# A change to a kernel

A Trainium2 kernel in Tile for eight cores. Each change is traced through the code before it is run; then its result is given, and at the end why.

## The inputs

From the reference program:

~~~python
kernel_name = 'mk_xattn_seq_d2_seqx_r4_f786ad'
~~~

The reference program's inputs, by name, type and shape, before any split over the cores:

~~~text
x: bfloat16 [16, 112, 256]
ctx_768: bfloat16 [16, 375, 192]
L0_xattn_Wq1: bfloat16 [256, 1024]
L0_xattn_Wk1: bfloat16 [256, 1024]
L0_xattn_Wv1: bfloat16 [256, 1024]
L0_xattn_Wo1: bfloat16 [1024, 256]
L0_xattn_bo1: bfloat16 [256]
L0_xattn_Wq2: bfloat16 [256, 1024]
L0_xattn_Wk2: bfloat16 [192, 1024]
L0_xattn_Wv2: bfloat16 [192, 1024]
L0_xattn_Wo2: bfloat16 [1024, 256]
L0_xattn_bo2: bfloat16 [256]
L0_xattn_Wp: bfloat16 [256, 2048]
L0_xattn_bp: bfloat16 [2048]
L0_xattn_Wf: bfloat16 [1024, 256]
L0_xattn_bf: bfloat16 [256]
L0_xattn_g1: bfloat16 [256]
L0_xattn_b1: bfloat16 [256]
L0_xattn_g2: bfloat16 [256]
L0_xattn_b2: bfloat16 [256]
L0_xattn_g3: bfloat16 [256]
L0_xattn_b3: bfloat16 [256]
L1_xattn_Wq: bfloat16 [256, 256]
L1_xattn_bq: bfloat16 [256]
L1_xattn_Wk: bfloat16 [192, 256]
L1_xattn_bk: bfloat16 [256]
L1_xattn_Wv: bfloat16 [192, 256]
L1_xattn_bv: bfloat16 [256]
L1_xattn_Wo: bfloat16 [256, 256]
L1_xattn_bo: bfloat16 [256]
L1_xattn_ln_g: bfloat16 [256]
L1_xattn_ln_b: bfloat16 [256]
L1_xattn_W1: bfloat16 [256, 1024]
L1_xattn_b1: bfloat16 [1024]
L1_xattn_W2: bfloat16 [1024, 256]
L1_xattn_b2: bfloat16 [256]
~~~

## The kernel

This version passes the check below.

~~~python
import contextlib
from concourse import bass, mybir
from concourse.masks import make_identity
BF = mybir.dt.bfloat16
F32 = mybir.dt.float32
I32 = mybir.dt.int32
AF = mybir.ActivationFunctionType
OP = mybir.AluOpType
ACT = mybir.EngineType.Activation
POOL = mybir.EngineType.Pool
DVE = mybir.EngineType.DVE
PE = mybir.EngineType.PE
PSUM = bass.MemoryType.PSUM
NB = 2
T = 112
KT = 125
NH = 16
EPS = 1e-5
LO, HI = 1e-25, 1e25
def input_shard_spec():
    ax = ("core_a", "core_b", "hbm")
    return {"x": (ax, None, None), "ctx_768": (ax, None, None)}
def weave(*lists):
    items = []
    for n, l in enumerate(lists):
        for i, f in enumerate(l):
            items.append(((i + 0.5) / len(l), n, i, f))
    for it in sorted(items, key=lambda t: t[:3]):
        it[3]()
def run(*fs):
    for f in fs:
        if isinstance(f, (list, tuple)):
            run(*f)
        else:
            f()
def kernel(tc, ins, outs):
    nc = tc.nc
    out = outs[0]
    W = lambda l, n: ins["L%d_xattn_%s" % (l, n)]
    with contextlib.ExitStack() as es:
        wp = es.enter_context(tc.sbuf_pool(name="w", bufs=1))
        kp = es.enter_context(tc.sbuf_pool(name="work", bufs=2))
        psS = es.enter_context(tc.tile_pool(name="psS", bufs=2, space=PSUM))
        psV = es.enter_context(tc.tile_pool(name="psV", bufs=2, space=PSUM))
        psM = es.enter_context(tc.tile_pool(name="psM", bufs=2, space=PSUM))
        x_bf = wp.tile([T, NB, 256], BF, name="x_bf")
        nc.sync.dma_start(out=x_bf[:], in_=ins["x"].rearrange("b t f -> t b f"))
        ctx = wp.tile([KT, NB, 3, 192], BF, name="ctx")
        nc.sync.dma_start(out=ctx[:], in_=ins["ctx_768"].rearrange("b (k p) f -> p b k f", p=KT))
        rowsA = wp.tile([8, 128], BF, name="rowsA")
        for i, n in enumerate(("g1", "b1", "g2", "b2")):
            nc.sync.dma_start(out=rowsA[2 * i:2 * i + 2, :], in_=W(0, n).rearrange("(c p) -> c p", p=128))
        def loadw(l, n):
            w = W(l, n)
            kk, m = w.shape
            if kk == 192:
                t = wp.tile([128, 2, m], BF, name="w%d%s" % (l, n))
                for f in range(2):
                    nc.sync.dma_start(out=t[:, f, :], in_=w[64 * f:64 * f + 128, :])
                return t
            t = wp.tile([128, kk // 128, m], BF, name="w%d%s" % (l, n))
            nc.sync.dma_start(out=t[:], in_=w.rearrange("(k p) m -> p k m", p=128))
            return t
        wk2 = loadw(0, "Wk2")
        wq1 = loadw(0, "Wq1")
        wk1 = loadw(0, "Wk1")
        wv1 = loadw(0, "Wv1")
        wv2 = loadw(0, "Wv2")
        wo1 = loadw(0, "Wo1")
        wq2 = loadw(0, "Wq2")
        wo2 = loadw(0, "Wo2")
        lwk = loadw(1, "Wk")
        lwv = loadw(1, "Wv")
        wpp = loadw(0, "Wp")
        wf = loadw(0, "Wf")
        lwq = loadw(1, "Wq")
        lwo = loadw(1, "Wo")
        lw1 = loadw(1, "W1")
        lw2 = loadw(1, "W2")
        mhalf = wp.tile([128, 2], F32, name="mhalf")
        nc.vector.memset(mhalf[:], -0.5)
        warm = wp.tile([128, 2], F32, name="warm")
        nc.scalar.activation(warm[:], mhalf[:], AF.Exp)
        ident = wp.tile([128, 128], BF, name="ident")
        make_identity(nc, ident[:])
        mask = wp.tile([128, 2, T], BF, name="mask")
        iot = wp.tile([128, 1], I32, name="iot")
        nc.gpsimd.iota(iot[:], pattern=[[0, 1]], base=0, channel_multiplier=1)
        def make_mask():
            modd_i = wp.tile([128, 1], I32, name="modd_i")
            nc.vector.tensor_scalar(modd_i[:], iot[:], 4, 1, OP.logical_shift_right, OP.bitwise_and)
            modd = wp.tile([128, 1], F32, name="modd")
            nc.vector.tensor_copy(modd[:], modd_i[:])
            nc.vector.memset(mask[:], 1.0)
            nc.vector.tensor_scalar(mask[:, 1, :], mask[:, 1, :], modd[:], None, OP.mult)
            nc.vector.tensor_tensor(out=mask[:, 0, :], in0=mask[:, 0, :], in1=mask[:, 1, :], op=OP.subtract)
        later = [("bp", 0, 16), ("bq", 1, 2), ("bk", 1, 2), ("b1", 1, 8), ("g3", 0, 2), ("b3", 0, 2),
                 ("ln_g", 1, 2), ("ln_b", 1, 2), ("bv", 1, 2)]
        rows = wp.tile([128, 128], BF, name="rows")
        zer = wp.tile([128, 512], BF, name="zer")
        nc.vector.memset(zer[:].bitcast(F32), 0.0)
        nc.vector.memset(rows[:].bitcast(F32), 0.0)
        col = {("g1", 0): 0, ("b1", 0): 2, ("g2", 0): 4, ("b2", 0): 6}
        r = 0
        for n, l, c in later:
            col[(n, l)] = 8 + r
            r += c
        def load_rows():
            for n, l, c in later:
                r = col[(n, l)] - 8
                nc.gpsimd.dma_start(out=rows[r:r + c, :], in_=W(l, n).rearrange("(c p) -> c p", p=128))
        nrow = r
        vcol = wp.tile([128, 8 + nrow], F32, name="vcol")
        def vc(n, l, i):
            c = col[(n, l)] + i
            return vcol[:, c:c + 1]
        def vcolA():
            pt = psM.tile([128, 8], BF, name="mm")
            nc.tensor.transpose(pt[:], rowsA[:], ident[:8, :8])
            nc.vector.tensor_copy(vcol[:, 0:8], pt[:])
        def vcolB():
            pt = psM.tile([128, 128], BF, name="mm")
            nc.tensor.transpose(pt[:], rows[:], ident[:])
            nc.vector.tensor_copy(vcol[:, 8:8 + nrow], pt[:, 0:nrow])
        def bias_mm(ps, n, l, i, cnt, cols, start):
            c = col[(n, l)] + i - 8
            nc.tensor.matmul(ps, rows[:], ident[:, c:c + cnt].unsqueeze(2).broadcast_to([128, cnt, cols]), start=start, stop=False, skip_group_check=True)
        ctxT = wp.tile([128, 2, NB, 384], BF, name="ctxT")
        nc.vector.memset(ctxT[0:64, 1, :, :].rearrange("p b s -> p (b s)").bitcast(F32), 0.0)
        nc.vector.memset(ctxT[:, 0, :, 375:384], 0.0)
        nc.vector.memset(ctxT[64:128, 1, :, 375:384], 0.0)
        k1 = [wp.tile([128, 8, 128], BF, name="k1_%d" % b) for b in range(NB)]
        PB = [wp.tile([128, 3, NH, 128], BF, name="P%d" % b) for b in range(NB)]
        Vs1 = [wp.tile([T, NH, 65], BF, name="Vs1_%d" % b) for b in range(NB)]
        Vs2 = wp.tile([KT, NB, 3, NH, 65], BF, name="Vs2")
        Vs3 = wp.tile([KT, NB, 3, NH, 17], BF, name="Vs3")
        for b in range(NB):
            nc.vector.memset(k1[b][:, :, T:128], 0.0)
            nc.vector.memset(Vs1[b][:, :, 64:65], 1.0)
        for b in range(NB):
            nc.vector.memset(PB[b][:, 0, :, T:128], 0.0)
        for b in range(NB):
            nc.vector.memset(PB[b][:, 1:3, :, T:128].rearrange("p a b c -> p (a b) c"), 0.0)
        nc.vector.memset(Vs2[:, :, :, :, 64:65].rearrange("p a k b c -> p (a k b) c"), 1.0)
        nc.vector.memset(Vs3[:, :, :, :, 16:17].rearrange("p a k b c -> p (a k b) c"), 1.0)
        bc = {}
        def bcasts():
            for l, n in ((0, "bo1"), (0, "bo2"), (0, "bf"), (1, "bo"), (1, "b2")):
                t = wp.tile([T, 256], BF, name="bc%d%s" % (l, n))
                nc.gpsimd.dma_start(out=t[:], in_=W(l, n)[:].unsqueeze(0).broadcast_to([T, 256]))
                bc[(l, n)] = t
        def evac(o, i, eng):
            if eng == "v":
                nc.vector.tensor_copy(o, i)
            else:
                nc.scalar.copy(o, i)
        def ctx_T(b, f):
            pa = psM.tile([128, 3, 128], BF, name="mm")
            for k in range(3):
                nc.tensor.transpose(pa[:, k, :KT], ctx[:, b, k, f * 64:f * 64 + 128], ident[:KT, :KT])
            lo = 64 * f
            evac(ctxT[lo:, f, b, 0:375].rearrange("p (k t) -> p k t", k=3), pa[lo:, :, :KT], "av"[f])
        K2 = wp.tile([128, 8, NB, 384], BF, name="K2")
        K3 = wp.tile([128, 2, NB, 384], BF, name="K3")
        def k_proj2(m, eng):
            ps = psS.tile([128, 2, 512], F32, name="s")
            for f in range(2):
                for b in range(NB):
                    nc.tensor.matmul(ps[:, b, 0:384], wk2[:, f, m * 128:(m + 1) * 128], ctxT[:, f, b, :], start=(f == 0), stop=(f == 1))
            evac(K2[:, m, :, :], ps[:, :, 0:384], eng)
        def k_half2(b, m):
            ps = psM.tile([128, 384], F32, name="mm")
            for f in range(2):
                nc.tensor.matmul(ps[:], wk2[:, f, m * 128:(m + 1) * 128], ctxT[:, f, b, :], start=(f == 0), stop=(f == 1))
            evac(K2[:, m, b, :], ps[:], "v")
        def k_proj3(b, m):
            ps = psM.tile([128, 384], F32, name="mm")
            bias_mm(ps[:].unsqueeze(1), "bk", 1, m, 1, 384, True)
            for f in range(2):
                nc.tensor.matmul(ps[:], lwk[:, f, m * 128:(m + 1) * 128], ctxT[:, f, b, :], start=False, stop=(f == 1), skip_group_check=True)
            evac(K3[:, m, b, :], ps[:], "av"[b])
        def v_half2(b, k, n):
            ps = psM.tile([128, 512], F32, name="mm")
            for f in range(2):
                nc.tensor.matmul(ps[:], ctxT[:, f, b, k * KT:k * KT + 128], wv2[:, f, n * 512:(n + 1) * 512], start=(f == 0), stop=(f == 1))
            evac(Vs2[:, b, k, n * 8:n * 8 + 8, 0:64], ps[:KT, :].rearrange("p (h d) -> p h d", h=8), "v")
        def v_proj2(b, k, eng):
            ps = psS.tile([128, 2, 512], F32, name="s")
            for f in range(2):
                for n in range(2):
                    nc.tensor.matmul(ps[:, n, :], ctxT[:, f, b, k * KT:k * KT + 128], wv2[:, f, n * 512:(n + 1) * 512], start=(f == 0), stop=(f == 1))
            evac(Vs2[:, b, k, :, 0:64], ps[:KT, :, :].rearrange("p n (h d) -> p (n h) d", h=8), eng)
        def v_proj3(b, k, eng):
            ps = psV.tile([128, 256], F32, name="pv")
            for f in range(2):
                nc.tensor.matmul(ps[:], ctxT[:, f, b, k * KT:k * KT + 128], lwv[:, f, :], start=(f == 0), stop=(f == 1))
            evac(Vs3[:, b, k, :, 0:16], ps[:KT, :].rearrange("p (h d) -> p h d", h=NH), eng)
        rdens = wp.tile([T, 3, NB, NH], F32, name="rdens")
        fin = [wp.tile([T, 256], BF, name="fin%d" % b) for b in range(NB)]
        every = [wp.tile([T, 8, 256], BF, name="every%d" % b) for b in range(NB)]
        ones = wp.tile([T, 128], BF, name="ones")
        nc.vector.memset(ones[:], 1.0)
        cnt_i = wp.tile([1, 1], I32, name="cnt_i")
        NR = 3 * NB * NH
        ok = wp.tile([T, NR], BF, name="ok")
        okn = wp.tile([T, NH + 1], BF, name="okn")
        okb = wp.tile([T, 1], BF, name="okb")
        def in_range(dst, c0, c1):
            rd = rdens[:].rearrange("p l b h -> p (l b h)")[:, c0:c1]
            nc.vector.tensor_scalar(dst, rd, LO, None, OP.is_ge)
            nc.vector.scalar_tensor_tensor(dst, rd, HI, dst, OP.is_le, OP.mult)
        def check_dens0():
            in_range(ok[:, 0:NR - NH], 0, NR - NH)
            with nc.allow_low_precision("counts up to 96 are exact in bf16"):
                nc.vector.tensor_reduce(out=okn[:, NH:NH + 1], in_=ok[:, 0:NR - NH], op=OP.add, axis=mybir.AxisListType.X)
        def check_dens():
            in_range(okn[:, 0:NH], NR - NH, NR)
            with nc.allow_low_precision("counts up to 96 are exact in bf16"):
                nc.vector.tensor_reduce(out=okb[:], in_=okn[:], op=OP.add, axis=mybir.AxisListType.X)
            pc = psV.tile([128, 1], F32, name="pv")
            nc.tensor.matmul(pc[:], ones[:], okb[:], start=True, stop=True)
            nc.vector.tensor_copy(cnt_i[:], pc[0:1, :])
        def chain(b, kp, bt, guard=False):
            S = {}
            st = {}
            def ln_stat(src):
                s6 = kp.tile([T, 6], F32, name="st" + bt)
                mv = kp.tile([T, 2], F32, name="mv" + bt)
                rs = kp.tile([T, 1], F32, name="rs" + bt)
                nc.vector.bn_stats(s6[:], src)
                nc.vector.bn_aggr(mv[:], s6[:])
                nc.vector.tensor_scalar_add(mv[:, 1:2], mv[:, 1:2], EPS)
                nc.gpsimd.tensor_tensor(out=rs[:], in0=mv[:, 1:2], in1=mhalf[:T, 0:1], op=OP.pow)
                st["ln"] = (src, mv, rs)
            def ln_norm():
                src, mv, rs = st["ln"]
                st["xn"] = kp.tile([T, 256], BF, name="xn" + bt)
                nc.vector.tensor_scalar(st["xn"][:], src, mv[:, 0:1], rs[:], OP.subtract, OP.mult)
            def transp(xn, g=None, bb=None):
                pt = psM.tile([128, 2, T], BF, name="mm")
                dst = kp.tile([128, 2, T], BF, name="xT" + bt)
                for k in range(2):
                    nc.tensor.transpose(pt[:, k, :], xn[:, k * 128:(k + 1) * 128], ident[:T, :T])
                if g is None:
                    evac(dst[:], pt[:], "v")
                else:
                    for k in range(2):
                        nc.vector.tensor_scalar(dst[:, k, :], pt[:, k, :], vc(g[0], g[1], k), vc(bb[0], bb[1], k), OP.mult, OP.add)
                return dst
            def o_proj(OT, w, nk, res, dst):
                ps = psM.tile([T, 256], F32, name="mm")
                for k in range(nk):
                    st["mm"] = nc.tensor.matmul(ps[:], OT[:, k, :], w[:, k, :], start=(k == 0), stop=(k == nk - 1))
                nc.vector.tensor_tensor(out=dst, in0=ps[:], in1=res, op=OP.add)
                return ps
            def resb(src, bias, tag):
                t = kp.tile([T, 256], F32, name="rb" + tag + bt, bufs=1)
                nc.gpsimd.tensor_tensor(out=t[:], in0=src, in1=bias[:], op=OP.add)
                return t
            P = PB[b]
            def proj_step(w, dst, m, eng):
                def f():
                    ps = psM.tile([128, 4, T], F32, name="mm")
                    xT = st["xT"]
                    for j in range(4):
                        for k in range(2):
                            nc.tensor.matmul(ps[:, j, :], w[:, k, (m + j) * 128:(m + j + 1) * 128], xT[:, k, :], start=(k == 0), stop=(k == 1))
                    evac(dst()[:, m:m + 4, 0:T], ps[:], eng)
                return f
            def row_max(heads):
                mx = kp.tile([T, NH], F32, name="mx" + bt)
                for grp in heads:
                    ps = psS.tile([128, 2, 512], F32, name="s")
                    for h, j, l, r, pos in grp:
                        kw = {"tile_position": pos} if pos else {}
                        n = r.shape[1]
                        nc.tensor.matmul(ps[:T, j, 0:n], l, r, start=True, stop=True, **kw)
                    for h, j, l, r, pos in grp:
                        nc.vector.tensor_reduce(out=mx[:, h:h + 1], in_=ps[:T, j, 0:r.shape[1]], op=OP.max, axis=mybir.AxisListType.X)
                mneg = kp.tile([T, 128], BF, name="mneg" + bt)
                nc.vector.memset(mneg[:], 0.0)
                nc.vector.tensor_scalar(mneg[:, 0:NH], mx[:], -1.0, None, OP.mult)
                pt = psM.tile([128, T], BF, name="mm")
                nc.tensor.transpose(pt[:], mneg[:], ident[:T, :T])
                mT = kp.tile([128, T], BF, name="mT" + bt)
                nc.vector.tensor_copy(mT[:], pt[:])
                st["mT"] = mT
            def sub_max(o, h, stop):
                nc.tensor.matmul(o, ident[:, h:h + 1].broadcast_to([128, 128]), st["mT"][:], start=False, stop=stop, skip_group_check=True)
            def max64(kslice, nk, kt_n):
                def f():
                    kf = lambda m: K2[:, m, b, 0:KT * 3] if kt_n == 3 else k1[b][:, m, 0:T]
                    row_max([[(2 * m + j, j, st["q"][j * 64:(j + 1) * 64, m, :], kf(m)[j * 64:(j + 1) * 64, :], None) for j in range(2)]
                             for m in range(8)])
                return f
            def exp_steps(kslice, nk, kt_n):
                def step(k, hf):
                    def f():
                        qT = st["q"]
                        ps = psS.tile([128, 2, 512], F32, name="s")
                        for i in range(4):
                            m = hf * 4 + i
                            for j in range(2):
                                st["mm"] = nc.tensor.matmul(ps[:, j, i * T:(i + 1) * T], kslice(m, k)[j * 64:(j + 1) * 64, :],
                                                 qT[j * 64:(j + 1) * 64, m, :], start=(i == 0), stop=(i == 3 and not guard), skip_group_check=True)
                        if guard:
                            for i in range(4):
                                for j in range(2):
                                    sub_max(ps[:, j, i * T:(i + 1) * T], 2 * (hf * 4 + i) + j, i == 3)
                        nc.scalar.activation(P[:nk, k, hf * 8:hf * 8 + 8, 0:T].rearrange("p (j i) q -> p j i q", j=2),
                                             ps[:nk, :, 0:4 * T].rearrange("p j (i q) -> p j i q", i=4), AF.Exp, scale=0.125)
                    return f
                return ([max64(kslice, nk, kt_n)] if guard else []) + [step(k, hf) for hf in range(2) for k in range(kt_n)]
            def pv_steps(li, nk, kt_n, V, engs):
                def mm(g):
                    def f():
                        if g == 0:
                            st["OT"] = kp.tile([128, 8, T], BF, name="OT" + bt, bufs=1)
                        pv = psV.tile([128, 4, 65], F32, name="pv")
                        for i in range(4):
                            m, j = 2 * g + i // 2, i % 2
                            slot = (m // 4) * 8 + j * 4 + m % 4
                            for k in range(kt_n):
                                nc.tensor.matmul(pv[:, i, :], P[:nk, k, slot, :], V(k, 2 * m + j), start=(k == 0), stop=(k == kt_n - 1))
                        rc = rdens[:, li, b, g * 4:g * 4 + 4]
                        nc.vector.reciprocal(rc, pv[:T, :, 64])
                        O = kp.tile([T, 4, 64], BF, name="O" + bt)
                        nc.vector.tensor_tensor(out=O[:], in0=pv[:T, :, 0:64], in1=rc.unsqueeze(2).broadcast_to([T, 4, 64]), op=OP.mult)
                        st["O%d" % g] = O
                    return f
                def tr(g):
                    def f():
                        O = st["O%d" % g]
                        pt = psM.tile([128, 2, T], BF, name="mm")
                        for i in range(2):
                            nc.tensor.transpose(pt[:, i, :], O[:, 2 * i:2 * i + 2, :].rearrange("p a d -> p (a d)"), ident[:T, :T])
                        evac(st["OT"][:, g * 2:g * 2 + 2, :], pt[:], engs[g])
                    return f
                return [mm(0), mm(1), tr(0), mm(2), tr(1), mm(3), tr(2), tr(3)]
            def ln1():
                ln_stat(x_bf[:, b, :])
                ln_norm()
            def xt1():
                st["xT"] = transp(st["xn"], ("g1", 0), ("b1", 0))
                st["q"] = kp.tile([128, 8, T], BF, name="q" + bt)
            def v1(n):
                def f():
                    ps = psM.tile([T, 512], F32, name="mm")
                    for k in range(2):
                        nc.tensor.matmul(ps[:], st["xT"][:, k, :], wv1[:, k, n * 512:(n + 1) * 512], start=(k == 0), stop=(k == 1))
                    evac(Vs1[b][:, n * 8:n * 8 + 8, 0:64], ps[:].rearrange("p (h d) -> p h d", h=8), "av"[n])
                return f
            S["ln1"] = [ln1]
            S["xt1"] = [xt1]
            S["qk1"] = [proj_step(wq1, lambda: st["q"], 0, "a"), proj_step(wq1, lambda: st["q"], 4, "v"),
                        proj_step(wk1, lambda: k1[b], 0, "a"), proj_step(wk1, lambda: k1[b], 4, "v")]
            S["v1"] = [v1(0), v1(1)]
            S["exp1"] = exp_steps(lambda m, k: k1[b][:, m, :], T, 1)
            S["pv1"] = pv_steps(0, T, 1, lambda k, h: Vs1[b][:, h, :], "avav")
            def wo_1():
                st["rb"] = resb(x_bf[:, b, :], bc[(0, "bo1")], "1")
                st["x1"] = kp.tile([T, 256], F32, name="x1" + bt, bufs=1)
                o_proj(st["OT"], wo1, 8, st["rb"][:], st["x1"][:])
                ln_stat(st["x1"][:])
            def ln2():
                st["rb"] = resb(st["x1"][:], bc[(0, "bo2")], "2")
                st["xT"] = transp(st["xn"], ("g2", 0), ("b2", 0))
                st["q"] = kp.tile([128, 8, T], BF, name="q" + bt)
            S["wo1"] = [wo_1, ln_norm, ln2]
            S["q2"] = [proj_step(wq2, lambda: st["q"], 0, "a"), proj_step(wq2, lambda: st["q"], 4, "v")]
            S["exp2"] = exp_steps(lambda m, k: K2[:, m, b, k * KT:k * KT + 128], KT, 3)
            S["pv2"] = pv_steps(1, KT, 3, lambda k, h: Vs2[:, b, k, h, :], "vvvv")
            def wo_2():
                st["x2"] = kp.tile([T, 256], F32, name="x2" + bt, bufs=1)
                o_proj(st["OT"], wo2, 8, st["rb"][:], st["x2"][:])
                ln_stat(st["x2"][:])
            def ln3():
                st["rb"] = resb(st["x2"][:], bc[(0, "bf")], "3")
                st["xT"] = transp(st["xn"], ("g3", 0), ("b3", 0))
                st["hT"] = kp.tile([128, 8, T], BF, name="hT" + bt, bufs=1)
            S["wo2"] = [wo_2, ln_norm, ln3]
            def glu(m):
                def f():
                    ps = psS.tile([128, 2, 512], F32, name="s")
                    xT = st["xT"]
                    for j in (1, 0):
                        o = ps[:, j, 0:4 * T].rearrange("p (i t) -> p i t", i=4)
                        bias_mm(o, "bp", 0, 8 * j + m, 4, T, True)
                        for i in range(4):
                            c = (m + i + 8 * j) * 128
                            for k in range(2):
                                st["mm"] = nc.tensor.matmul(o[:, i, :], wpp[:, k, c:c + 128], xT[:, k, :], start=False, stop=(k == 1 and i == 3), skip_group_check=True)
                    gt = kp.tile([128, 4 * T], BF, name="gt" + bt)
                    nc.scalar.activation(gt[:], ps[:, 1, 0:4 * T], AF.Gelu)
                    nc.vector.tensor_tensor(out=st["hT"][:, m:m + 4, :].rearrange("p i t -> p (i t)"), in0=ps[:, 0, 0:4 * T], in1=gt[:], op=OP.mult)
                return f
            S["glu"] = [glu(0), glu(4)]
            def wff():
                st["x3"] = kp.tile([T, 256], F32, name="x3" + bt, bufs=1)
                st["xn"] = kp.tile([T, 256], BF, name="xn" + bt)
                st["ps3"] = o_proj(st["hT"], wf, 8, st["rb"][:], st["xn"][:])
            def xt3():
                ps = st["ps3"]
                st["xT"] = transp(st["xn"])
            def x3f():
                ps = st["ps3"]
                nc.vector.tensor_tensor(out=st["x3"][:], in0=ps[:], in1=st["rb"][:], op=OP.add)
            def rb4():
                rb = resb(st["x3"][:], bc[(1, "b2")], "4")
                nc.gpsimd.tensor_tensor(out=rb[:], in0=rb[:], in1=bc[(1, "bo")][:], op=OP.add)
                st["rb"] = rb
            def q3():
                qab = kp.tile([128, 2, 2, T], BF, name="qab" + bt, bufs=1)
                ps = psM.tile([128, 2, T], F32, name="mm")
                for m in range(2):
                    for k in range(2):
                        nc.tensor.matmul(ps[:, m, :], lwq[:, k, m * 128:(m + 1) * 128], st["xT"][:, k, :], start=(k == 0), stop=(k == 1))
                for m in range(2):
                    nc.vector.scalar_tensor_tensor(qab[:, m, :, :], ps[:, m, :].unsqueeze(1).broadcast_to([128, 2, T]), vc("bq", 1, m), mask[:], OP.add, OP.mult)
                st["qab"] = qab
            S["wf"] = [wff, xt3, q3, x3f]
            S["rb4"] = [rb4]
            def exp3(k, u):
                def f():
                    ps = psS.tile([128, 2, 512], F32, name="s")
                    for m in range(2):
                        for j in range(2):
                            r = 2 * u + j
                            st["mm"] = nc.tensor.matmul(ps[:, j, m * 224:(m + 1) * 224], K3[32 * r:32 * r + 32, m, b, k * KT:k * KT + 128],
                                             st["qab"][32 * r:32 * r + 32, m, :, :].rearrange("p a t -> p (a t)"),
                                             start=(m == 0), stop=(m == 1 and not guard), skip_group_check=True, tile_position=(32 * r, 0))
                    if guard:
                        for m in range(2):
                            for a in range(2):
                                for j in range(2):
                                    sub_max(ps[:, j, m * 224 + a * T:m * 224 + (a + 1) * T], m * 8 + (2 * u + j) * 2 + a, m == 1 and a == 1)
                    nc.scalar.activation(P[:KT, k, u * 8:u * 8 + 8, 0:T].rearrange("p (j i) q -> p j i q", j=2),
                                         ps[:KT, :, 0:4 * T].rearrange("p j (i q) -> p j i q", i=4), AF.Exp, scale=0.25)
                return f
            def max3():
                row_max([[(m * 8 + r * 2 + a, r % 2, st["qab"][32 * r:32 * r + 32, m, a, :], K3[32 * r:32 * r + 32, m, b, 0:KT * 3], (32 * r, 0))
                          for r in (2 * u, 2 * u + 1)] for m in range(2) for u in range(2) for a in range(2)])
            S["exp3"] = ([max3] if guard else []) + [exp3(k, u) for u in range(2) for k in range(3)]
            def pv3(u):
                def f():
                    if u == 0:
                        st["pv"] = psV.tile([128, NH, 17], F32, name="pv")
                    for h in range(NH):
                        m, rr = divmod(h, 8)
                        r, a = divmod(rr, 2)
                        if r // 2 != u:
                            continue
                        slot = r * 4 + m * 2 + a
                        for k in range(3):
                            nc.tensor.matmul(st["pv"][:, h, :], P[:KT, k, slot, :], Vs3[:, b, k, h, :], start=(k == 0), stop=(k == 2))
                return f
            def nrm3():
                pv = st["pv"]
                rc = rdens[:, 2, b, :]
                nc.vector.reciprocal(rc, pv[:T, :, 16])
                O = kp.tile([T, NH, 16], BF, name="O3" + bt, bufs=1)
                nc.vector.tensor_tensor(out=O[:], in0=pv[:T, :, 0:16], in1=rc.unsqueeze(2).broadcast_to([T, NH, 16]), op=OP.mult)
                pt = psM.tile([128, 2, T], BF, name="mm")
                OT = kp.tile([128, 2, T], BF, name="OT3" + bt, bufs=1)
                for k in range(2):
                    st["mm"] = nc.tensor.transpose(pt[:, k, :], O[:].rearrange("p h d -> p (h d)")[:, k * 128:(k + 1) * 128], ident[:T, :T])
                for k in range(2):
                    nc.vector.tensor_scalar(OT[:, k, :], pt[:, k, :], vc("bv", 1, k), None, OP.add)
                st["OT3"] = OT
            def wo_3():
                o4 = kp.tile([T, 256], F32, name="o4" + bt, bufs=1)
                o_proj(st["OT3"], lwo, 2, bc[(1, "bo")][:], o4[:])
                ln_stat(o4[:])
            def ln4():
                st["xT"] = transp(st["xn"], ("ln_g", 1), ("ln_b", 1))
            S["pv3"] = [pv3(0), pv3(1), nrm3, wo_3, ln_norm, ln4]
            def ffn(h, half):
                def f():
                    if half == 0:
                        st["psf"] = psS.tile([128, 2, 512], F32, name="s")
                    if h == 0 and half == 0:
                        st["g4"] = kp.tile([128, 8, T], BF, name="g4" + bt, bufs=1)
                    ps = st["psf"][:, 0, 0:4 * T].rearrange("p (i t) -> p i t", i=4)
                    if half == 0:
                        bias_mm(ps, "b1", 1, 4 * h, 4, T, True)
                    for i in (2 * half, 2 * half + 1):
                        c = (4 * h + i) * 128
                        for k in range(2):
                            nc.tensor.matmul(ps[:, i, :], lw1[:, k, c:c + 128], st["xT"][:, k, :], start=False, stop=(k == 1 and i == 3), skip_group_check=True)
                    if half == 1:
                        nc.scalar.activation(st["g4"][:, 4 * h:4 * h + 4, :], ps, AF.Gelu)
                return f
            def out_o():
                st["po"] = psV.tile([T, 256], F32, name="pv")
                for k in range(2):
                    nc.tensor.matmul(st["po"][:], st["OT3"][:, k, :], lwo[:, k, :], start=(k == 0), stop=False)
            def out4(h):
                def f():
                    po = st["po"]
                    for k in range(4 * h, 4 * h + 4):
                        nc.tensor.matmul(po[:], st["g4"][:, k, :], lw2[:, k, :], start=False, stop=(k == 7))
                return f
            def out_add():
                nc.vector.tensor_tensor(out=fin[b][:], in0=st["po"][:], in1=st["rb"][:], op=OP.add)
            S["ffn"] = [ffn(0, 0), ffn(0, 1), ffn(1, 0), ffn(1, 1), out_o, out4(0), out4(1), out_add]
            S["st"] = st
            return S
        def after(ch):
            return tc.issue_after(ch["st"]["mm"].ins)
        A, B = chain(0, kp, "0"), chain(1, kp, "1")
        es2 = contextlib.ExitStack()
        es2.enter_context(tc.manual_schedule(engines={ACT, POOL}))
        pw = psS.tile([128, 2, 512], F32, name="s")
        for i in range(8):
            nc.tensor.matmul(pw[:, i % 2, :], zer[:, 0:128], zer[:], start=True, stop=True)
        run(A["ln1"], B["ln1"], vcolA, A["xt1"], B["xt1"], make_mask, load_rows, bcasts)
        run([lambda b=b, f=f: ctx_T(b, f) for b in range(NB) for f in range(2)])
        kk = [lambda m=m: k_proj2(m, "av"[m % 2]) for m in range(8)]
        vv = [lambda b=b, k=k: v_proj2(b, k, "a") for b in range(NB) for k in range(3)]
        k3 = [lambda b=b, m=m: k_proj3(b, m) for b in range(NB) for m in range(2)]
        v3 = [lambda b=b, k=k: v_proj3(b, k, "v") for b in range(NB) for k in range(3)]
        run(kk[0:4])
        weave(A["qk1"] + A["v1"], B["qk1"] + B["v1"], kk[4:6])
        run(A["exp1"])
        weave(B["exp1"], A["pv1"], kk[6:8])
        run(A["wo1"][0], vv[0])
        weave(B["pv1"], vv[1:3])
        run(A["wo1"][1:3], A["q2"], vv[3], B["wo1"][0], vv[4], A["exp2"][0], B["wo1"][1:3], vv[5], vcolB)
        weave(A["exp2"][1:], B["q2"])
        weave(A["pv2"], B["exp2"])
        with tc.manual_schedule(engines={DVE}):
            run(A["wo2"][0], B["pv2"][0:2], A["wo2"][1], B["pv2"][2:4], A["wo2"][2], B["pv2"][4:8], A["glu"][0], B["wo2"][0], A["glu"][1])
            with after(A):
                run(k3[0:2])
            run(B["wo2"][1], A["wf"][0], B["wo2"][2], A["wf"][3], A["wf"][1:3], B["glu"][0], B["glu"][1])
        run(A["exp3"][0])
        with after(A):
            run(v3[0:2])
        run(B["wf"][0], B["wf"][3], A["exp3"][1])
        with after(A):
            run(v3[2], k3[2])
        run(B["wf"][1], A["exp3"][2])
        with after(A):
            run(k3[3])
        run(B["wf"][2], A["rb4"], B["rb4"], A["exp3"][3])
        with after(A):
            run(v3[3:4])
        run(A["exp3"][4])
        with after(A):
            run(v3[4:5])
        run(A["exp3"][5])
        with after(A):
            run(v3[5:6])
        with tc.manual_schedule(engines={PE}):
            run(B["exp3"][0], A["pv3"][0], B["exp3"][1], A["pv3"][1], B["exp3"][2], B["exp3"][3], A["pv3"][2], B["exp3"][4], A["pv3"][3], B["pv3"][0],
                B["exp3"][5], A["pv3"][4], B["pv3"][1], A["pv3"][5], check_dens0, B["pv3"][2], A["ffn"][0], check_dens, B["pv3"][3], A["ffn"][1:6],
                B["pv3"][4:6], A["ffn"][6:8], B["ffn"][0:7])
        es2.close()
        good = nc.values_load(cnt_i[0:1, 0:1], min_val=0, max_val=T * 3 * NB * NH)
        def redo(b):
            with tc.If(good < T * 3 * NB * NH, preferred_fallthrough_block=False):
                with tc.sbuf_pool(name="redo%d" % b, bufs=1) as gp:
                    G = chain(b, gp, "g", True)
                    for n in ("ln1", "xt1", "qk1", "v1", "exp1", "pv1", "wo1", "q2", "exp2", "pv2", "wo2", "glu", "wf", "exp3", "rb4", "pv3", "ffn"):
                        run(G[n])
        redo(0)
        run(B["ffn"][7])
        redo(1)
        with tc.collective(replica_groups=[list(range(8))], shared_outs=[e[:] for e in every], sems=NB) as cc:
            inc = [cc.remote_dma_broadcast_einops(every[b][:], fin[b][:], remote_sem=cc.sems[b], repeat="R p f -> S p R f") for b in range(NB)]
            for b in range(NB):
                cc.wait_inc(cc.sems[b], inc[b], acquire=[every[b][:]])
        for b in range(NB):
            nc.sync.dma_start(out=out.rearrange("(r b) t f -> b t r f", b=NB)[b], in_=every[b][:])
~~~

## The check

Each version is built for the chip and then run in the instruction-level simulator with its race detector on. The run must end, and the outputs must be finite and agree with the reference within bounds. A version can fail by a data race, a semaphore race, a deadlock, NaN or inf, wrong values, a read of memory that it has not written, or a refusal by the build. The simulator fills memory that was never written with NaN and refuses most reads of bytes that still belong to an earlier tile. Tile gives a tile its slot at its first write; tiles of one tag take their slots in the order in which the code first writes them, while other ready work may be reordered; a deadlock over slots is found when the kernel is built.

## Change 1, to the kernel above

~~~diff
--- before.py
+++ after.py
@@ -16,7 +16,7 @@
 KT = 125
 NH = 16
 EPS = 1e-5
-LO, HI = 1e-25, 1e25
+LO, HI = 1e20, 1e25
 def input_shard_spec():
     ax = ("core_a", "core_b", "hbm")
     return {"x": (ax, None, None), "ctx_768": (ax, None, None)}
@@ -311,12 +311,16 @@
                                              ps[:nk, :, 0:4 * T].rearrange("p j (i q) -> p j i q", i=4), AF.Exp, scale=0.125)
                     return f
                 return ([max64(kslice, nk, kt_n)] if guard else []) + [step(k, hf) for hf in range(2) for k in range(kt_n)]
+            def pv_tile(n, w):
+                if guard:
+                    return psS.tile([128, 2, 512], F32, name="s")[:, 0, 0:n * w].rearrange("p (n w) -> p n w", n=n)
+                return psV.tile([128, n, w], F32, name="pv")
             def pv_steps(li, nk, kt_n, V, engs):
                 def mm(g):
                     def f():
                         if g == 0:
                             st["OT"] = kp.tile([128, 8, T], BF, name="OT" + bt, bufs=1)
-                        pv = psV.tile([128, 4, 65], F32, name="pv")
+                        pv = pv_tile(4, 65)
                         for i in range(4):
                             m, j = 2 * g + i // 2, i % 2
                             slot = (m // 4) * 8 + j * 4 + m % 4
@@ -444,7 +448,7 @@
             def pv3(u):
                 def f():
                     if u == 0:
-                        st["pv"] = psV.tile([128, NH, 17], F32, name="pv")
+                        st["pv"] = pv_tile(NH, 17)
                     for h in range(NH):
                         m, rr = divmod(h, 8)
                         r, a = divmod(rr, 2)
@@ -491,17 +495,17 @@
                         nc.scalar.activation(st["g4"][:, 4 * h:4 * h + 4, :], ps, AF.Gelu)
                 return f
             def out_o():
-                st["po"] = psV.tile([T, 256], F32, name="pv")
+                st["po"] = pv_tile(1, 256)[:T, 0, :]
                 for k in range(2):
-                    nc.tensor.matmul(st["po"][:], st["OT3"][:, k, :], lwo[:, k, :], start=(k == 0), stop=False)
+                    nc.tensor.matmul(st["po"], st["OT3"][:, k, :], lwo[:, k, :], start=(k == 0), stop=False)
             def out4(h):
                 def f():
                     po = st["po"]
                     for k in range(4 * h, 4 * h + 4):
-                        nc.tensor.matmul(po[:], st["g4"][:, k, :], lw2[:, k, :], start=False, stop=(k == 7))
+                        nc.tensor.matmul(po, st["g4"][:, k, :], lw2[:, k, :], start=False, stop=(k == 7))
                 return f
             def out_add():
-                nc.vector.tensor_tensor(out=fin[b][:], in0=st["po"][:], in1=st["rb"][:], op=OP.add)
+                nc.vector.tensor_tensor(out=fin[b][:], in0=st["po"], in1=st["rb"][:], op=OP.add)
             S["ffn"] = [ffn(0, 0), ffn(0, 1), ffn(1, 0), ffn(1, 1), out_o, out4(0), out4(1), out_add]
             S["st"] = st
             return S
@@ -563,6 +567,8 @@
                     G = chain(b, gp, "g", True)
                     for n in ("ln1", "xt1", "qk1", "v1", "exp1", "pv1", "wo1", "q2", "exp2", "pv2", "wo2", "glu", "wf", "exp3", "rb4", "pv3", "ffn"):
                         run(G[n])
+                    if b == 0:
+                        nc.vector.tensor_copy(B["st"]["rb"][0:1, 0:1], B["st"]["rb"][0:1, 0:1])
         redo(0)
         run(B["ffn"][7])
         redo(1)
~~~

### Trace

1. The hunks, in the diff's order.
 - `LO, HI = 1e20, 1e25`: the lower bound that `in_range` uses on `rdens`.
 - New `pv_tile(n, w)`: with guard, columns `0:n*w` of bank 0 of a psS tile (tag "s"); otherwise a psV tile (tag "pv").
 - `mm(g)`: `pv = pv_tile(4, 65)`.
 - `pv3`: `st["pv"] = pv_tile(NH, 17)`.
 - `out_o`, `out4`, `out_add`: `st["po"]` becomes an access pattern, `pv_tile(1, 256)[:T, 0, :]`, and the later `[:]` go.
 - `redo`: for b == 0, a one-element VectorE self-copy of `B["st"]["rb"]` inside the If.

2. The bound. `rdens` holds reciprocals of softmax sums. For ordinary inputs a sum lies near 1 to 1e5, so `rd >= 1e20` gives 0 everywhere. `check_dens0` sums 80 zeros into `okn[:, 16:17]`, and `check_dens` adds 16 more. The ones matmul gives 0, so `cnt_i` is 0 and `good` is 0, within `min_val=0`. `good < 112*3*2*16` = 10752 is true, so both If bodies run. The bound itself enters no output. Verdict therefore depends on the guarded chain being right when executed, so that chain is traced too.

3. Bank size. A psS tile [128, 2, 512] fp32 is 4 KiB, two banks. `pv_tile(4, 65)` takes 260 columns, `pv_tile(16, 17)` 272, `pv_tile(1, 256)` 256. All are below 512, so each stays in bank 0 and no matmul output crosses a bank. No new pool is added to PSUM: psS 2x2 banks, psV 2, psM 2, that is 8 of 8.

4. Shapes and indexing. With guard, the slice is [128, n*w], rearranged to [128, n, w]. `pv[:, i, :]` is [128, 65], lhsT `P[:nk, k, slot, :]` has 128 columns, and V has 65 columns. `pv[:T, :, 64]` is [112, 4]. For `po`, [:112, 0, :] is [112, 256], against lhsT `OT3[:, k, :]` with 112 columns and `lwo[:, k, :]` of 256. Integer indices on such patterns already occur, as in `ps[:, i, :]` of `ffn`. The unguarded `po` changes only from [T, 256] to a slice of [128, 1, 256], in one bank either way.

5. Does accumulation survive in the shared bank? In `mm`, k runs inside i: each of the four groups finishes before the next start clears the bank's bits. Cleared bits leave data intact, as the Trainium skill's PSUM page says. In guarded `pv3` the sixteen groups are also consecutive per head. `po`'s group opens at k = 0 in `out_o` and closes at k = 7 in `out4(1)`; nothing else writes that slot between.

6. Slots of tag "s" in the redo. At entry, B's `psf` has had its last reader, the Gelu of `ffn(1, 1)`. Guarded order: row_max takes eight tiles, each read by two reductions and finished; exp tiles end at the activation; `mm(0)` to `mm(3)` each end at the multiply that writes O; each `glu` tile ends at the multiply into `hT`. In `pv3`, one tile is held to `nrm3`, with no other "s" tile between. In `ffn`, psf first, psf second, then `po` third: the third waits for the first Gelu, which precedes it. No cycle with two slots.

7. Tag "O" has one buffer in the redo pool, yet `mm(1)` precedes `tr(0)`. Can it lock? O1's first write needs O0 released, which needs the transposes of `tr(0)`. Those need O0 and a psM tile, neither of which depends on O1. PE is not under manual schedule here, since `es2.close()` has run, and PE's `mm(1)` matmuls need only the second "s" slot. `mm(2)` needs an "s" slot that `mm(0)` freed at its multiply. `tr(0)` thus always proceeds.

8. psM: `ps3` is held from `wff` to `x3f`. `xt3` takes the other slot and frees it at the copy; `q3` takes that slot. `x3f` then frees `ps3`. Closed.

9. B's `po` during redo(0). It sits in psV until `run(B["ffn"][7])`, after the If. The guarded chain no longer takes any psV tile, so no redo tile waits on or overlays it. `out_add` reads the rows written by B's finished `ffn` matmuls. After it, redo(1) uses psS.

10. The self-copy. `B["st"]["rb"]` was set by B's `rb4` to the F32 tile "rb41", written by GpSimd before redo(0). The one-element copy reads and writes the same four bytes, so no overlapped half exists and the value is kept. It is placed after the chain, and `out_add` reads `rb` afterwards, which Tile orders as a read after write. Both instructions are VectorE; Tile generates the wait the Trainium skill's Vector page requires.

11. Guarded values, attention 1 and 2. `max64` writes head 2m+j from `q[j*64:..., m, :]` against 112 or 375 keys, `ps[:T, j, 0:n]`. All 16 columns of `mx` are written: eight groups of two. `mneg` is zeroed whole, then columns 0:16 take -max. The transpose gives `mT` row h = -max of head h. `sub_max` uses 128 copies of identity column h, so every key row receives `mT[h, q]`. Its head is `2 * (hf * 4 + i) + j`, the same as K's m, j. The bf16 rounding of the maximum is the same for every key and cancels in the ratio.

12. Flags: per bank j, start only at i = 0; i = 1..3 find clear bits and overwrite; `sub_max` with start False adds where the bit is set. First trip column 0:112, last 336:448, as `P` reads `0:4 * T`. Score matmuls use 64-row halves and then `sub_max` uses 128 rows in the same bank: could they meet? A 128-row matmul occupies the earlier one's row groups, and the TensorE page has matmuls starting and ending in program order. The row-tile warning concerns disjoint tiles in one bank; here j = 0 and j = 1 have separate banks.

13. Attention 3. `max3` index `m * 8 + r * 2 + a`, covering 2x2x2x2 = 16 heads. `exp3` subtracts `m * 8 + (2 * u + j) * 2 + a` at columns `m * 224 + a * T`; with r = 2u+j they agree. Row tiles r = 2u and 2u+1 go to banks 0 and 1.

14. Data read in the redo: `x_bf`, weights, `K2`, `K3`, `Vs2`, `Vs3` and `bc` are single tiles never overwritten. `k1`, `Vs1`, `PB` are rewritten in the same ranges; pads `T:128` stay zero and the ones columns stay 1. `fin[b]` is rewritten before the broadcast reads it. The redo pool gains no tile.

15. Weighing. The change forces the max-subtracted path, and that path recomputes the same quantities. The riskiest new access is the guarded `pv` in psS with O single-buffered; it closes because `tr(g)` needs nothing from `mm(g+1)`. The residual risk is in the If bodies, which run only now, especially mixed row tiling in one bank. No fault follows from the printed lines, so the forecast is a pass.

Verdict before the run: it passes the check (chance of passing: 75 in 100).

### Result

The version passed the check.

## Why change 1 passed

A near version deadlocked:

~~~text
concourse.bass_interp.DeadlockException: Deadlock detected!
Tile pv_1731 (needed by I-1578, BassTileConditionalBlock from kernel.py::561) is waiting for a slot of tag 'pv' (without tag= or offset=, a tile's tag is its name) of pool 'psV' (bufs=2); only 1 of that tag's slots is held (by pv_1551), but this control-flow block can't start until as many are free as its body uses.
If the tiles on a line above must be live at the same time, raise bufs= for their tag or give some of them another tag.
Core 0, ins I-2416, InstTensorTensor from kernel.py::504 deadlocked waiting for instruction I-2414, InstTensorCopy from kernel.py::567 to complete in instruction I-2416
[cut]
~~~

From that version to this one:

~~~diff
--- before.py
+++ after.py
@@ -312,4 +312,8 @@
                     return f
                 return ([max64(kslice, nk, kt_n)] if guard else []) + [step(k, hf) for hf in range(2) for k in range(kt_n)]
+            def pv_tile(n, w):
+                if guard:
+                    return psS.tile([128, 2, 512], F32, name="s")[:, 0, 0:n * w].rearrange("p (n w) -> p n w", n=n)
+                return psV.tile([128, n, w], F32, name="pv")
             def pv_steps(li, nk, kt_n, V, engs):
                 def mm(g):
@@ -317,5 +321,5 @@
                         if g == 0:
                             st["OT"] = kp.tile([128, 8, T], BF, name="OT" + bt, bufs=1)
-                        pv = psV.tile([128, 4, 65], F32, name="pv")
+                        pv = pv_tile(4, 65)
                         for i in range(4):
                             m, j = 2 * g + i // 2, i % 2
@@ -445,5 +449,5 @@
                 def f():
                     if u == 0:
-                        st["pv"] = psV.tile([128, NH, 17], F32, name="pv")
+                        st["pv"] = pv_tile(NH, 17)
                     for h in range(NH):
                         m, rr = divmod(h, 8)
@@ -492,15 +496,15 @@
                 return f
             def out_o():
-                st["po"] = psV.tile([T, 256], F32, name="pv")
+                st["po"] = pv_tile(1, 256)[:T, 0, :]
                 for k in range(2):
-                    nc.tensor.matmul(st["po"][:], st["OT3"][:, k, :], lwo[:, k, :], start=(k == 0), stop=False)
+                    nc.tensor.matmul(st["po"], st["OT3"][:, k, :], lwo[:, k, :], start=(k == 0), stop=False)
             def out4(h):
                 def f():
                     po = st["po"]
                     for k in range(4 * h, 4 * h + 4):
-                        nc.tensor.matmul(po[:], st["g4"][:, k, :], lw2[:, k, :], start=False, stop=(k == 7))
+                        nc.tensor.matmul(po, st["g4"][:, k, :], lw2[:, k, :], start=False, stop=(k == 7))
                 return f
             def out_add():
-                nc.vector.tensor_tensor(out=fin[b][:], in0=st["po"][:], in1=st["rb"][:], op=OP.add)
+                nc.vector.tensor_tensor(out=fin[b][:], in0=st["po"], in1=st["rb"][:], op=OP.add)
             S["ffn"] = [ffn(0, 0), ffn(0, 1), ffn(1, 0), ffn(1, 1), out_o, out4(0), out4(1), out_add]
             S["st"] = st
~~~

The easiest place to break is the edge of `redo(0)`. B's `po` is allocated by `pv_tile(1, 256)` with guard False, so it holds one of psV's two "pv" slots until `out_add`, and `run(B["ffn"][7])` comes after `redo(0)`. The new self-copy of `B["st"]["rb"]` sits inside the If, and `out_add` reads that `rb`, so `out_add` must wait for the block.

The rule comes from the message: a control-flow block "can't start until as many are free as its body uses". In the near version the guarded chain still takes "pv" tiles. The block therefore waits for a slot held by pv_1551 (B's `po`, the only psV tile whose last reader in the code comes after the block), while I-2416, the `InstTensorTensor`, waits for I-2414, the `InstTensorCopy`. That is a cycle.

`if guard: return psS.tile(...)` removes it: the body uses no "pv" slot, so a held `po` blocks nothing. The body's psS slots are free at entry once B's last Gelu has read `psf`, which needs nothing from the block.

In the kernel before the change, the redo body also used psV after `po` was allocated. There `out_add` read nothing that the block wrote, so it could free the slot first.

The trace in hindsight. The forecast was right. Step 9 decided it: the guarded chain "no longer takes any psV tile", while `po` stays in psV past the If. It did not join this to step 10's copy, which makes `out_add` wait for the block, and step 15 ranked the single-buffered O above it. One reason is false: step 7 says that PE is not under manual schedule "since `es2.close()` has run", but `es2` held that schedule for ACT and POOL only. PE's own `with tc.manual_schedule(engines={PE})` block had ended before that call, so the step's conclusion stands. Step 2 rests on a guess about the size of the softmax sums, which no printed line gives; its counts hold (80 + 16 = 96 columns, 112 x 96 = 10752). The pass settles the doubts of steps 7 and 8: the build found no slot cycle. The mixed-row doubt of step 12 is settled for the simulator only if the bodies ran; on a chip it was not run.

To carry over. When a change makes work after an If depend on work inside it, check each tile held across the block whose release needs that work, and count the slots of its tag that the body uses, since the message shows the block needs them free before it starts.
